# A change to a kernel

A Trainium2 kernel in raw Bass. Each change is traced through the code before it is run; then its result is given, and at the end why.

## The inputs

The reference program's inputs, by name, type and shape:

~~~text
x: float32 [8, 1024, 1024]
ctx_512: float32 [8, 64, 256]
L0_xattn_Wq: float32 [1024, 1024]
L0_xattn_Wkv_expand: float32 [2048, 256]
L0_xattn_Wout: float32 [1024, 1024]
L0_ffn_weight: bfloat16 [1024, 1024]
~~~

## The kernel

This version passes the check below. Parts that the changes do not touch are left out, as marked.

~~~python
from contextlib import ExitStack
import concourse.bass as bass
from concourse import mybir
F32 = mybir.dt.float32
F16 = mybir.dt.float16
BF16 = mybir.dt.bfloat16
U32 = mybir.dt.uint32
ALU = mybir.AluOpType
ACT = mybir.ActivationFunctionType
AX = mybir.AxisListType
ROWS_MAX = bass.bass_isa.ReduceOp.max
P = 128
HD = 64
# ... lines 14 to 29 left out
def xattn_ffn_kernel(nc, x, ctx, Wq, Wkv, Wout, Wffn, out):
    B, S, H = x.shape
    SK, L = ctx.shape[1:]
    NH = H // HD
    NP = NH // 2
    CT = H // P
    LT = L // P
    TB = S // P
    T = B * TB
    KEYS = B * SK
    HALF = 512
    REST = SK - 1
    RH = NH // 2 * REST
# ... lines 43 to 45 left out
    with ExitStack() as scope:
        def sb(name, shape, dt):
            return scope.enter_context(nc.sbuf_tensor(name, shape, dt))
        def sem(name):
            return scope.enter_context(nc.semaphore(name))
# ... lines 51 to 55 left out
        n_buf = sb("n_buf", [P, 2, NP, H], F16)
        k_rows = sb("k_rows", [P, 2, NP, SK], F16)
        v_rows = sb("v_rows", [P, 2, NP, SK], F16)
        w8_raw = sb("w8_raw", [P, CT, H], BF16)
        tile_space = sb("tile_space", [P, 13, H], F32)
# ... lines 61 to 73 left out
        xt_buf = [halves(i) for i in (5, 8)]
        pt_buf = [halves(i) for i in (10, 11)]
        xt_blocks = [blocks(i) for i in (5, 8)]
        pt_blocks = [blocks(i) for i in (10, 11)]
        ident = sb("ident", [P, P], F32)
# ... lines 79 to 84 stand in the diff
        to_f16 = sb("to_f16", [P, 4], F32)
        from_f16 = sb("from_f16", [P, 4], F32)
        score_scale = sb("score_scale", [P, 1], F32)
        out_scale = sb("out_scale", [P, 1], F32)
# ... lines 89 to 96 left out
        wait_carrier = sb("wait_carrier", [P, 1], F32)
# ... lines 98 to 106 left out
        quant_a, quant_b = quant_ab[:, 0:T], quant_ab[:, T:2 * T]
# ... lines 108 to 110 left out
        ps_all = scope.enter_context(nc.psum_tensor("ps_all", [P, 4 * H], F32))
        ps_s, ps_o, ps_x, ps_p = (ps_all[:, i * H:(i + 1) * H] for i in range(4))
# ... lines 113 to 116 left out
        wkv_f = tile_space[:, 8:12, :].rearrange("p a (b l) -> p (a b) l", l=L)
# ... lines 118 to 120 left out
        w8_flat = w8_raw[:].rearrange("p j c -> p (j c)").bitcast(F16)
        k_split = [w8_flat[:, i:i + 4096].rearrange("p (j k) -> p j k", k=KEYS) for i in (0, 4096)]
        V_SLOTS = (9, 10, 11, 2)
        v_split = [tile_space[:, i, :].bitcast(F16).rearrange("p (s j k) -> p s j k", s=2, k=KEYS) for i in V_SLOTS]
# ... lines 125 to 131 stand in the diff
        const_made = sem("const_made")
        got_ctx = sem("got_ctx")
        got_wkv = [sem(f"got_wkv{q}") for q in range(4)]
# ... lines 135 to 140 left out
        kv_read = sem("kv_read")
        peak_rows = sem("peak_rows")
        peak_turned = sem("peak_turned")
        peak_read = sem("peak_read")
        wout_sum = sem("wout_sum")
        wkv_sum = sem("wkv_sum")
        wout_hi = sem("wout_hi")
        wout_lo = sem("wout_lo")
# ... lines 149 to 171 left out
        grow_free = [sem("grow_free0"), sem("grow_free1")]
# ... lines 173 to 209 left out
        w8_read = sem("w8_read")
        quant_ready = sem("quant_ready")
        a_done = sem("a_done")
        got_x1 = [sem(f"got_x1_{i}") for i in range(16)]
        u_ready = sem("u_ready")
        v_ready = sem("v_ready")
        v_first = sem("v_first")
# ... lines 217 to 224 left out
        y_full = sem("y_full")
        y_ready = sem("y_ready")
# ... lines 227 to 237 stand in the diff
        flat_n = flat(n_buf)
        v_t, a_t = ([flat_n[:, i * 2048:(i + 1) * 2048].bitcast(F32) for i in (k, k + 1)] for k in (0, 2))
        r_t = [tile_space[:, 10, :].bitcast(BF16)[:, i * H:(i + 1) * H] for i in (0, 1)]
        rt_t = [tile_space[:, 11, :].bitcast(BF16)[:, i * H:(i + 1) * H] for i in (0, 1)]
        y_t = [tile_space[:, 12, :].bitcast(BF16)[:, i * H:(i + 1) * H] for i in (0, 1)]
        rows_buf, turned_buf = (wq_stack[:].rearrange("p h c -> p (h c)")[:, i:i + 4 * H].bitcast(BF16)
                                .rearrange("p (k c) -> p k c", k=4) for i in (0, 4 * H))
# ... lines 245 to 253 stand in the diff
            return kept_x1[t - KEPT] if isinstance(t, int) and t >= KEPT else x2[i]
        def tile_of(n, parity):
            return n if isinstance(n, int) and n < 2 else n + 1 if parity == 0 else n - 1
        y_ps = [ps_all[:, 0:H], ps_all[:, HALF:HALF + H]]
        r_ps = ps_all[:, 3 * HALF:4 * HALF].bitcast(BF16)
        u_ps = [ps_x, ps_p]
        ORDER0 = "soxsoxposxpos"
# ... lines 261 to 270 stand in the diff
        grow_ps = [ps_p, ps_x]
        AMAX_AT = {(1, 2): (0, 1), (1, 3): (2, 3), (1, 4): (4, 5), (1, 5): (6, 7)}
        QUANT_AT = {(3 + a // 2, 2 + a % 2 * 2): a for a in range(CT)}
# ... lines 274 to 306 left out
        def _(sp):
# ... lines 308 to 311 left out
            def load_wkv(q):
                sp.dma_start(wkv_f[:, 4 * q:4 * q + 4, :], wkv_rows[:, 4 * q:4 * q + 4, :]).then_inc(got_wkv[q], 16)
            def load_x(to, got, t, e):
                sp.dma_start(to[e], x_rows[bass.ds(t * P, P), :]).then_inc(got[e], 16)
# ... lines 316 to 337 left out
            def first_v(g2):
                part = slice(2 * g2, 2 * g2 + 2)
                sp.wait_ge(kv_read, 5 + g2)
                for s in range(2):
                    sp.dma_start(v_rows[:, s, part, :], v_split[g2][:, s, :, 0:SK]).then_inc(got_v, 16)
# ... lines 343 to 347 left out
            sp.wait_ge(kv_read, 4)
# ... lines 349 to 359 left out
            def next_k(b):
                sp.wait_ge(grow_full[1], uses(b - 1, 0, CT - 1) + 1)
                load_k(lambda s: kv_dram[s, :, 0:NP, bass.ds(b * SK, SK)])
            def next_v(b):
                sp.wait_ge(grow_full[1], uses(b - 1, 1, CT - 1) + 1)
# ... lines 365 to 393 left out
            def load_x1(t, i):
                sp.dma_start(x2[i], x1_dram[bass.ds(t * P, P), :]).then_inc(got_x1[i], 16)
            def store_out(t, i):
                sp.wait_ge(sum_ready, t + 1)
                sp.dma_start(out_rows[bass.ds(t * P, P), :], x2_at(t, i)).then_inc(out_stored[i], 16)
# ... lines 399 to 404 left out
            for e in range(2):
                sp.wait_ge(x1_stored[e], 16 * (KEPT // 2))
            sp.wait_ge(x1_done, KEPT)
# ... lines 408 to 434 left out
            for k in range(2):
                cols = slice((1 - k) * HALF, (2 - k) * HALF)
                sp.wait_ge(end_sum, k + 1)
                sp.dma_start(out_rows[(T - 1) * P:T * P, cols], kept_x1[TB - 1][:, cols]).then_inc(out_stored[X2 - 1], 16)
            for i in range(X2):
                sp.wait_ge(out_stored[i], 16 * (T // X2) + (16 if i == X2 - 1 else 0))
# ... lines 441 to 443 left out
        def _(pool):
            nc.gpsimd.memset(ident[:], 0.0).then_inc(const_made, 1)
            nc.gpsimd.memset(causal[:], 0.0).then_inc(const_made, 1)
            nc.gpsimd.memset(minus_half[:], -0.5).then_inc(const_made, 1)
            pool.wait_ge(const_made, 3)
            nc.gpsimd.affine_select(out=ident[:], in_=ident[:], compare_op=ALU.not_equal, fill=1.0, base=0,
                                    pattern=[[-1, P]], channel_multiplier=1).then_inc(const_made, 1)
            nc.gpsimd.affine_select(out=causal[:], in_=causal[:], compare_op=ALU.is_ge, fill=MASKED, base=0,
                                    pattern=[[-1, SK]], channel_multiplier=1).then_inc(const_made, 1)
# ... lines 453 to 458 stand in the diff
            with pool.Fori(0, T // 2) as j:
                inverse_deviation(2 * j, 0)
# ... lines 461 to 465 left out
            def add_y(t, i):
                pool.wait_ge(y_ready, t + 1)
                nc.gpsimd.tensor_tensor(x2_at(t, i), x2_at(t, i), y_t[i % 2], ALU.add).then_inc(sum_ready, 1)
# ... lines 469 to 474 left out
        def _(pe):
            use = [0]
            def next_slot():
# ... lines 478 to 480 left out
                if before in KV_USES:
                    pe.wait_ge(kv_read, KV_USES.index(before) + 1)
# ... lines 483 to 489 stand in the diff
                for a in range(KEYS // P):
                    mm = nc.tensor.transpose(to[:, (lt * 4 + a) * P:(lt * 4 + a + 1) * P],
                                             ctx_f[:, a, lt * P:(lt + 1) * P], ident[:])
            mm.then_inc(turned, 1)
            def turn_wkv(q):
                pe.wait_ge(got_wkv[q], 16)
                to = next_slot()
# ... lines 497 to 501 left out
            def expand(g2):
# ... lines 503 to 505 left out
                to = next_slot()
# ... lines 507 to 524 left out
            pe.wait_ge(peak_read, 1)
            expand(3)
            pe.wait_ge(kv_read, 1)
            turn_peaks(1)
            turn_wkv(2)
            pe.wait_ge(peak_read, 2)
# ... lines 531 to 536 left out
            pe.wait_ge(peak_read, 3)
            expand(6)
            expand(7)
            def make_m(ct, n, keys=lambda s, j: k_rows[:, s, j, :]):
                to = grow_ps[ct % 2]
                if not is_step(n, 0):
                    pe.wait_ge(grow_free[ct % 2], n)
                for j in range(NP):
                    for i, (ws, ks) in enumerate(PASSES):
                        for k, rows in enumerate((EVEN, ODD)):
                            h = 2 * j + k
                            mm = nc.tensor.matmul(to[:, place(h) * SK:(place(h) + 1) * SK],
                                                  wq_nat[ws][rows, j, ct * P:(ct + 1) * P], keys(ks, j)[rows],
                                                  start=(i == 0), stop=(i == len(PASSES) - 1))
# ... lines 551 to 557 stand in the diff
                pe.wait_ge(*WOUT_FREE[j])
                for a in range(CT):
                    mm = nc.tensor.transpose(WOUT_PS[j][:, a * P:(a + 1) * P], wout_f[:, a, j * P:(j + 1) * P], ident[:])
                mm.then_inc(wout_full, 1)
            def make_n_pair(b, m):
                if is_step(b, 0):
                    pe.wait_ge(wout_lo, (7, 7, 7, 8)[m])
                for k in range(2):
                    pe.wait_ge(grow_free[k], uses(b, 1, 2 * m + k))
                for i, (vs, ws) in enumerate(PASSES):
                    for half in range(2):
                        cols = slice(half * HALF, (half + 1) * HALF)
                        for q, j in enumerate((2 * m, 2 * m + 1)):
                            keys = (EVEN, ODD)[q]
                            for k, rows in enumerate((EVEN, ODD)):
                                mm = nc.tensor.matmul(grow_ps[k][keys, cols], v_rows[rows, vs, j, :],
                                                      wo_t[rows, ws, j, cols],
# ... lines 575 to 589 stand in the diff
                    weave(c + 1)
            def split_product(to, left, right, full, weave=lambda c: None, ready=lambda c: None, block=lambda c: c):
                for c in range(CT):
                    ready(c)
# ... lines 594 to 607 left out
            def turn_w8(a):
                pe.wait_ge(w8_ready, a + 1)
                if a >= 4:
                    pe.wait_ge(w8_read, a - 3)
                turn(w8_ps[a % 4], w8_raw[:, a, :], w8_full, ident_bf)
            def turn_last_p(s):
                if s == 0:
                    pe.wait_ge(w8_read, W8_EARLY)
                pe.wait_ge((p_hi, p_lo)[s], T)
                turn(last_p_ps[s], p_rows2[:, s, :], last_p_turned, ident_half)
            def step(b, tt, e, t):
# ... lines 619 to 623 left out
                if not known or t + 1 < T:
# ... lines 625 to 647 left out
                    def m_chunk(c):
                        if m_last:
                            pe.wait_ge(grow_free[c % 2], uses(b + 1, 0, c) + 1)
# ... lines 651 to 654 left out
                if b == 2 and is_step(tt, 5):
                    pe.wait_ge(w_amax_rows, 1)
                    nc.tensor.transpose(ps_x[:, 0:P], w_spread, ident[:]).then_inc(w_amax_turned, 1)
# ... lines 658 to 682 left out
                else:
                    def n_chunk(c):
                        if n_here:
                            pe.wait_ge(grow_free[c % 2], uses(b, 1, c) + 1)
                    if known and t == 0:
                        pe.wait_ge(wout_lo, CT)
# ... lines 689 to 694 left out
                    split_product(ps_o, pt_buf[e], n_buf, o_full, next_n, n_chunk, n_block)
            pe.wait_ge(wq_split, 4)
# ... lines 697 to 712 stand in the diff
            for a in range(W8_EARLY, CT):
                turn_w8(a)
            def turn_r(count, m, buf, first=False):
# ... lines 716 to 719 left out
            def linear(t, e, left, between=None):
                for k in range(2):
                    half = k ^ e
# ... lines 723 to 735 left out
            def linear_pair(q, i):
# ... lines 737 to 739 left out
                if known and k >= BY_DMA:
                    pe.wait_ge(evens_turned[i], (k - BY_DMA) // 4 * 16 + 16)
# ... lines 742 to 745 left out
                pe.wait_ge(rows_turned[i], q * 16 + 16 if i else q * 16)
                linear(t + 1, 1, turned_buf[:, i],
# ... lines 748 to 766 stand in the diff
            def copy_out(n, to):
                act.wait_ge(turned, n + 1)
                nc.scalar.activation(to, SLOTS0[n][:].rearrange("p (a k) -> p a k", a=2),
# ... lines 770 to 784 left out
            def sum_wout(a):
                act.wait_ge(got_wout[a // 2], 16)
                if a >= 2:
                    act.wait_ge(wout_sum, a - 1)
                nc.scalar.activation(unread[a % 2], wout_f[:, a, :], ACT.Abs, accum_out=peaks[:, a:a + 1]).then_inc(wout_sum, 1)
            def split_wout_hi(j):
                act.wait_ge(wout_full, j + 1)
                nc.scalar.activation(wo_t[:, 0, j, :], WOUT_PS[j][:], ACT.Copy, scale=to_f16[:, 2:3]).then_inc(wout_hi, 1)
# ... lines 793 to 796 left out
            def take_m(c, n):
                act.wait_ge(grow_full[c % 2], n + 1)
                nc.scalar.activation(keys_of(0, c), rest_of(grow_ps[c % 2][:]), ACT.Copy,
                                     scale=M_SCALE).then_inc(grow_hi[c % 2], 1)
            def x_high(t, e):
                act.wait_ge(xn_ready, t + 1)
                if not is_step(t, 0):
                    act.wait_ge(x_turned, 16 * t)
                nc.scalar.activation(x_rows2[:, 0, :], xn[e], ACT.Copy, scale=XN_SCALE).then_inc(x_hi, 1)
# ... lines 806 to 810 left out
            def exponentials(t):
                act.wait_ge(s_read, t + 1)
                nc.scalar.activation(ex, sub, ACT.Exp, scale=score_scale[:]).then_inc(exp_done, 1)
            def deviations(t, e):
                act.wait_ge(mean_ready, t + 1)
                nc.scalar.activation(dev[e], x1_at(t, e), ACT.Abs, bias=neg_mean[e][:]).then_inc(dev_ready, 1)
            def quotients(a, t):
# ... lines 818 to 821 left out
                nc.scalar.activation(sub, w8_raw[:, a, :], ACT.Copy, scale=small[:, 5:6]).then_inc(w_quot, 1)
            def w_magnitudes(a, t):
                act.wait_ge(w_value, a + 1)
                act.wait_ge(p_lo, t + 2)
                nc.scalar.activation(sub, ps_p[:], ACT.Abs, scale=ROUND_UNDER).then_inc(w_magnitude, 1)
            def copy_w8(a):
                act.wait_ge(w8_full, a + 1)
                nc.scalar.activation(w8_t[:, :, a * P:(a + 1) * P], w8_ps[a % 4].rearrange("p (c o) -> p c o", c=CT),
                                     ACT.Copy).then_inc(w8_read, 1)
            def step(b, tt, e, t):
                known = isinstance(t, int)
                last = known and t >= T - TB
                first = known and t == 0
                here = is_step(tt, 0)
                piece = QUANT_AT.get((b, tt))
                grow = is_step(tt, TB - 2) and not last
# ... lines 838 to 845 stand in the diff
                if not first:
                    deviations(t - 1, 1 - e)
                if grow:
                    grow_m(0)
                if here and not first:
                    grow_n(4)
                if piece is not None:
                    quotients(piece, t)
# ... lines 854 to 864 stand in the diff
                    grow_n(7)
                if grow:
                    grow_m(1)
                if last and 1 <= tt <= W8_EARLY:
# ... lines 869 to 891 left out
            x_high(0, 0)
            act.wait_ge(scales_made, 1)
            split_k_hi(0)
            split_k_hi(1)
# ... lines 896 to 901 stand in the diff
            copy_wkv(7, 2)
            copy_wkv(8, 3)
# ... lines 904 to 906 left out
            sum_wout(2)
            act.wait_ge(scales_made, 3)
            split_v_hi(0)
            split_wq_hi(3)
# ... lines 911 to 936 stand in the diff
                t, i = tile_of(n, e), tile_of(j, e) if isinstance(n, int) and n < 2 else j + 1 - 2 * e
                if not (isinstance(t, int) and t >= KEPT):
                    act.wait_ge(got_x1[i], (t - i) * (16 // X2) + 16)
                if not (isinstance(n, int) and n < 2):
                    act.wait_ge(r_ready, n - 1)
                nc.scalar.activation(u_ps[e], x2_at(t, i), ACT.Abs, bias=quant_b20[:, bass.ds(t, 1)],
# ... lines 943 to 950 stand in the diff
                act.wait_ge(y_full, t + 1)
                if not first:
# ... lines 953 to 976 stand in the diff
                    scaled(t, t % 2)
            act.wait_ge(sum_ready, T - 2)
            for k in range(2):
                cols = slice((1 - k) * HALF, (2 - k) * HALF)
# ... lines 981 to 984 left out
        def _(dve):
            steps = [0]
            def then(ins):
                steps[0] += 1
                ins.then_inc(dve_step, 1)
                dve.wait_ge(dve_step, steps[0])
# ... lines 991 to 997 left out
            def wkv_sums(q):
                dve.wait_ge(got_wkv[q], 16)
                then(nc.vector.tensor_reduce(hmax[:, 4 * q:4 * q + 4], wkv_f[:, 4 * q:4 * q + 4, :], AX.X, ALU.add,
                                             apply_absolute_value=True))
            def wq_peak(i):
                dve.wait_ge(got_wq[i], 16)
                then(nc.vector.tensor_reduce(small[:, 4 + i:5 + i], wq_f[:, 2 * i:2 * i + 2, :], AX.XY, ALU.max,
                                             apply_absolute_value=True))
# ... lines 1006 to 1011 left out
            def split_kv_lo(n, lo, hi, col):
                dve.wait_ge(kv_hi, KV_USES.index(n) + 1)
                nc.vector.scalar_tensor_tensor(out=lo, in0=SLOTS0[n][:].rearrange("p (a k) -> p a k", a=2),
                                               scalar=to_f16[:, col:col + 1], in1=hi, op0=ALU.mult,
                                               op1=ALU.subtract).then_inc(kv_read, 1)
# ... lines 1017 to 1021 left out
            def split_wout_lo(j):
                dve.wait_ge(wout_hi, j + 1)
                nc.vector.scalar_tensor_tensor(out=wo_t[:, 1, j, :], in0=WOUT_PS[j][:], scalar=to_f16[:, 2:3],
                                               in1=wo_t[:, 0, j, :], op0=ALU.mult,
                                               op1=ALU.subtract).then_inc(wout_lo, 1)
            def take_n(c, n):
                dve.wait_ge(grow_hi[c % 2], n + 1)
                nc.vector.scalar_tensor_tensor(out=n_buf[:, 1, n_block(c), :], in0=grow_ps[c % 2][:], scalar=N_SCALE,
                                               in1=n_buf[:, 0, n_block(c), :], op0=ALU.mult,
                                               op1=ALU.subtract).then_inc(grow_free[c % 2], 1)
            def take_m(c, n):
                dve.wait_ge(grow_hi[c % 2], n + 1)
                nc.vector.scalar_tensor_tensor(out=keys_of(1, c), in0=rest_of(grow_ps[c % 2][:]), scalar=M_SCALE,
                                               in1=keys_of(0, c), op0=ALU.mult,
                                               op1=ALU.subtract).then_inc(grow_free[c % 2], 1)
            def x_low(t, e):
                dve.wait_ge(x_hi, t + 1)
                nc.vector.scalar_tensor_tensor(out=x_rows2[:, 1, :], in0=xn[e], scalar=XN_SCALE, in1=x_rows2[:, 0, :],
                                               op0=ALU.mult, op1=ALU.subtract).then_inc(x_lo, 1)
            def p_low(t):
                dve.wait_ge(p_hi, t + 1)
                nc.vector.scalar_tensor_tensor(out=p_rows2[:, 1, :], in0=pr, scalar=P_SCALE, in1=p_rows2[:, 0, :],
                                               op0=ALU.mult, op1=ALU.subtract).then_inc(p_lo, 1)
            def variance(t, e):
                dve.wait_ge(got_xa[e], (t - e) * 8 + 16)
                for half in range(2):
                    nc.vector.bn_stats(stats_a[:, half, :], xa[e][:, half * HALF:(half + 1) * HALF]).then_inc(a_stats, 1)
# ... lines 1049 to 1052 left out
                nc.vector.tensor_scalar(veps[e][:], mv_a[e][:, 1:2], LN_EPS, None, ALU.add).then_inc(var_ready, 1)
            def normalise(t, e):
                dve.wait_ge(rstd_ready, t + 1)
                nc.vector.tensor_scalar(xn[e], xa[e], mv_a[e][:, 0:1], rstd[e][:], ALU.subtract,
                                        ALU.mult).then_inc(xn_ready, 1)
# ... lines 1058 to 1061 left out
            def mask_scores(t):
                dve.wait_ge(s_full, t + 1)
                for half in range(2):
                    bank = rest_scores[:, half]
                    mm = nc.vector.tensor_tensor(bank, bank, causal[:, 1:SK].unsqueeze(1).to_broadcast([P, NH // 2, REST]),
                                                 ALU.add)
                mm.then_inc(masked, 1)
            def maxima(t, masks=None):
                if masks is None:
                    dve.wait_ge(s_full, t + 1)
                else:
                    dve.wait_ge(masked, masks)
                nc.vector.tensor_reduce(by_bank(hmax[:]), rest_scores, AX.X, ALU.max).then_inc(max_done, 1)
                dve.wait_ge(max_done, t + 1)
                nc.vector.tensor_scalar(sub_heads[:, :, :, 0], by_bank(hmax[:]), -1.0, 0.0, ALU.mult,
                                        ALU.min).then_inc(key0_made, 1)
                dve.wait_ge(key0_made, t + 1)
                nc.vector.tensor_tensor(sub_heads[:, :, :, 1:SK], rest_scores,
                                        sub_heads[:, :, :, 0:1].to_broadcast([P, 2, NH // 2, REST]),
                                        ALU.add).then_inc(s_read, 1)
            def sums(t):
                dve.wait_ge(exp_done, t + 1)
                nc.vector.tensor_reduce(hsum[:], heads(ex), AX.X, ALU.add).then_inc(sum_done, 1)
            def probabilities(t):
# ... lines 1086 to 1088 left out
                nc.vector.tensor_tensor(heads(pr), heads(ex), across(hinv[:]), ALU.mult).then_inc(p_ready, 1)
            def residual(t, e, stored=True):
# ... lines 1091 to 1094 left out
                nc.vector.scalar_tensor_tensor(out=x1_at(t, e), in0=ps_o[:], scalar=out_scale[:], in1=xr[e], op0=ALU.mult,
                                               op1=ALU.add).then_inc(x1_ready, 1)
            def statistics(t, e):
                dve.wait_ge(x1_ready, t + 2)
                for half in range(2):
                    nc.vector.bn_stats(stats_b[:, half, :], x1_at(t, e)[:, half * HALF:(half + 1) * HALF]).then_inc(b_stats, 1)
# ... lines 1101 to 1104 left out
                nc.vector.tensor_scalar(neg_mean[e][:], mv_b[:, 0:1], -1.0, None, ALU.mult).then_inc(mean_ready, 1)
                nc.vector.tensor_copy(mean1[:, bass.ds(t, 1)], mv_b[:, 0:1]).then_inc(kept, 1)
                nc.vector.tensor_scalar(var1[:, bass.ds(t, 1)], mv_b[:, 1:2], LN_EPS, None, ALU.add).then_inc(kept, 1)
            def peak(t, e):
                dve.wait_ge(dev_ready, t + 1)
                nc.vector.tensor_reduce(peak1[:, bass.ds(t, 1)], dev[e], AX.X, ALU.max).then_inc(x1_done, 1)
# ... lines 1111 to 1123 left out
            def step(b, tt, e, t):
                known = isinstance(t, int)
                last = known and t >= T - TB
                ahead = not known or t + 2 < T
                here = is_step(tt, 0)
                grow_n = lambda c: take_n(c, uses(b, 1, c))
                grow_m = lambda c: take_m(c, uses(b + 1, 0, c))
                first = known and t == 0
# ... lines 1132 to 1136 left out
                if here and not first:
                    grow_n(2)
                    grow_n(3)
                if not first:
# ... lines 1141 to 1166 stand in the diff
                    w_values(piece)
# ... lines 1168 to 1174 stand in the diff
                    grow_n(6)
                    grow_n(7)
                if next_n:
# ... lines 1178 to 1186 stand in the diff
                if next_n:
                    take_n(1, uses(b + 1, 1, 1))
# ... lines 1189 to 1200 left out
                for a in AMAX_AT.get((b, tt), ()):
                    dve.wait_ge(got_w8, 32)
                    nc.vector.tensor_reduce(w_amax[:, a:a + 1], w8_raw[:, a, :], AX.X, ALU.max,
                                            apply_absolute_value=True).then_inc(w_amax_part, 1)
                if (b, tt) == (2, 0):
                    dve.wait_ge(w_amax_part, CT)
                    then(nc.vector.tensor_reduce(small[:, 0:1], w_amax[:], AX.X, ALU.max))
                    nc.vector.tensor_copy(w_spread, small[:, 0:1].to_broadcast([P, P])).then_inc(w_amax_rows, 1)
# ... lines 1209 to 1220 left out
            def spread_peaks(i, rows):
                nc.vector.tensor_copy(peak_spread[i].rearrange("p (k q) -> p k q", q=P),
                                      rows.unsqueeze(2).to_broadcast([P, 2 if i == 0 else 1, P])).then_inc(peak_rows, 1)
            def all_peaks(i, to):
                dve.wait_ge(peak_turned, i + 1)
                nc.vector.tensor_reduce(to, PEAK_PS[i].rearrange("p (k q) -> p k q", q=P), AX.X,
                                        ALU.max).then_inc(peak_read, 1)
                dve.wait_ge(peak_read, i + 1)
# ... lines 1229 to 1250 left out
            then(nc.vector.tensor_reduce(small[:, 13:14], small[:, 4:8], AX.X, ALU.max))
            spread_peaks(1, small[:, 13:14])
            split_k_lo(1)
            all_peaks(1, amax4_all[:, 0:1])
# ... lines 1255 to 1263 stand in the diff
            split_wq_lo(1)
            all_peaks(2, small[:, 14:15])
            then(nc.vector.tensor_tensor(amax4_all[:, 3:4], small[:, 10:11], small[:, 14:15], ALU.mult))
# ... lines 1267 to 1272 left out
            then(nc.vector.tensor_scalar(score_scale[:], from_f16[:, 0:1], from_f16[:, 1:2],
                                         1.0 / (M_SCALE * XN_SCALE * HD ** 0.5), ALU.mult, ALU.mult))
            take_m(0, 0)
            variance(1, 1)
# ... lines 1277 to 1300 stand in the diff
            probabilities(0)
            split_wout_lo(5)
# ... lines 1303 to 1309 left out
            for n, cols in enumerate(LAST_COLS):
                dve.wait_ge((o_part, o_part, o_full)[n], (1, 2, T)[n])
                nc.vector.scalar_tensor_tensor(out=kept_x1[TB - 1][:, cols], in0=LAST_PS[n][:, cols], scalar=out_scale[:],
                                               in1=xr[1][:, cols], op0=ALU.mult,
                                               op1=ALU.add).then_inc((end_step, end_step, x1_ready)[n], 1)
# ... lines 1315 to 1323 left out
            nc.vector.tensor_scalar(var1[:, T - 1:T], mv_b[:, 1:2], LN_EPS, None, ALU.add).then_inc(var1_ready, 1)
            nc.vector.tensor_copy(mean1[:, T - 1:T], mv_b[:, 0:1]).then_inc(kept, 1)
            dve.wait_ge(end_step, 8)
            nc.vector.tensor_reduce(edge[:, 0:1], edge[:, 0:3], AX.X, ALU.max).then_inc(end_step, 1)
            nc.vector.tensor_reduce(edge[:, 3:4], edge[:, 3:6], AX.X, ALU.min).then_inc(end_step, 1)
# ... lines 1329 to 1337 left out
            nc.vector.tensor_copy(spread, small[:, 2:3].to_broadcast([P, P])).then_inc(x_amax_rows, 1)
# ... lines 1339 to 1343 left out
            then(nc.vector.tensor_scalar(quant_a[:], rstd1[:], small[:, 7:8], None, ALU.mult))
            then(nc.vector.scalar_tensor_tensor(out=quant_b[:], in0=mean1[:], scalar=-1.0, in1=quant_a[:], op0=ALU.mult,
                                                op1=ALU.mult))
# ... lines 1347 to 1363 stand in the diff
                dve.wait_ge(a_done, n + 1)
                nc.vector.scalar_tensor_tensor(out=to, in0=u_ps[e], scalar=ROUND_LEAST, in1=a_t[e], op0=ALU.max,
# ... lines 1366 to 1369 left out
                    dve.wait_ge(y_full, tiles_done)
                nc.vector.tensor_copy(rt_t[buf], r_ps).then_inc(rt_ready, 1)
# ... lines 1372 to 1380 stand in the diff
            rounded(2, 0, rows_buf[:, 1])
            shifted(3, 1)
            dve.wait_ge(r_full, 1)
            rounded(3, 1, r_t[0])
            def quantise_pair(q, i):
                k = q * 4 + i
                by_dma = isinstance(k, int) and k + 1 >= BY_DMA
                shifted(2 * k + 2, 0)
                if not (isinstance(k, int) and k >= BY_DMA):
                    copy_rt(k + 1, (i + 1) % 2, {1: 1, 2: 2}[k] if isinstance(k, int) and k < 3 else 2 * k - 3)
# ... lines 1391 to 1396 stand in the diff
                        dve.wait_ge(evens_turned[(i + 1) % 4], (k + 1 - BY_DMA) // 4 * 16)
                    rounded(2 * k + 3, 1, even_rows[:, (i + 1) % 4])
                else:
                    dve.wait_ge(r_full, k + 1)
# ... lines 1401 to 1410 stand in the diff
                dve.wait_ge(y_part, k + 1)
                nc.vector.tensor_tensor(kept_x1[TB - 1][:, cols], kept_x1[TB - 1][:, cols], y_t[1][:, cols],
                                        ALU.add).then_inc(end_sum, 1)
# ... lines 1414 to 1432 left out
~~~

## The check

Each version is built for the chip and then run in the instruction-level simulator with its race detector on. The run must end, and the outputs must be finite and agree with the reference within bounds. A version can fail by a data race, a semaphore race, a deadlock, NaN or inf, wrong values, a read of memory that it has not written, or a refusal by the build. The simulator fills memory that was never written with NaN and refuses most reads of bytes that still belong to an earlier tile.

## Change 1, to the kernel above

~~~diff
--- before.py
+++ after.py
@@ -79,6 +79,7 @@
         ident_bf = sb("ident_bf", [P, P], BF16)
         ident_half = sb("ident_half", [P, P], F16)
         causal = sb("causal", [P, SK], F32)
+        causal_bf = sb("causal_bf", [P, SK], BF16)
         minus_half = sb("minus_half", [P, T], F32)
         peaks = sb("peaks", [P, 10], F32)
         amax4_all = sb("amax4_all", [P, 4], F32)
@@ -125,7 +126,7 @@
         wq_nat = [wq_stack[:].rearrange("p (j e) c -> p e j c", e=2)[:, s] for s in (0, 1)]
         peak_spread = [tile_space[:, 6, 0:2 * P], tile_space[:, 6, 2 * P:3 * P], tile_space[:, 6, 3 * P:4 * P],
                        tile_space[:, 3, 0:P]]
-        PEAK_PS = [ps_p[:, 0:2 * P], ps_s[:, 0:P], ps_o[:, 0:P], ps_o[:, 0:P]]
+        PEAK_PS = [ps_p[:, 0:2 * P], ps_s[:, 0:P], ps_o[:, 0:P], ps_p[:, 0:P]]
         unread = [tile_space[:, i, :] for i in (12, 7)]
         NG = 2 * NP
         EVEN, ODD = slice(0, HD), slice(HD, P)
@@ -227,11 +228,12 @@
         sum_ready = sem("sum_ready")
         out_stored = [sem(f"out_stored{i}") for i in range(16)]
         w8_t = wo_t[:, 0].bitcast(BF16)
-        w8_ps = [to[:, i:i + HALF].bitcast(BF16) for i in (0, HALF) for to in (ps_p, ps_x)]
+        w8_ps = [to[:, i:i + HALF].bitcast(BF16) for to, i in ((ps_p, 0), (ps_x, 0), (ps_x, HALF), (ps_p, HALF))]
         last_p_ps = [to[:, 0:HALF].bitcast(F16) for to in (ps_x, ps_p)]
         LAST_COLS = (slice(0, HALF), slice(HALF, HALF + HALF // 2), slice(HALF + HALF // 2, H))
         LAST_PS = (ps_s, ps_s, ps_o)
         W8_EARLY = 2
+        GAP_MATMULS, TURN_MATMULS = 21, 3
         X2 = 16
         x2_m = flat(m_buf).bitcast(F32).rearrange("p (i h) -> p i h", h=H)
         x2 = [x2_m[:, i, :] for i in range(8)] + [tile_space[:, i, :] for i in range(8)]
@@ -245,9 +247,11 @@
         KEPT = T - TB
         kept_x1 = [wq_stack[:].rearrange("p h c -> p (h c)")[:, i * 2 * H:(i + 1) * 2 * H].bitcast(F32) for i in range(4, 8)] + [
             wo_t[:, 1].rearrange("p j c -> p (j c)")[:, i * 2 * H:(i + 1) * 2 * H].bitcast(F32) for i in range(4)]
-        BY_DMA = 22
+        BY_DMA = 24
         even_rows, even_turned = (flat_n[:, i:i + 4 * H].bitcast(BF16).rearrange("p (k c) -> p k c", k=4)
                                   for i in (8 * H, 12 * H))
+        def late_odd(n):
+            return isinstance(n, int) and n % 2 == 1 and n >= 2 * BY_DMA
         def x1_at(t, e):
             return kept_x1[t - KEPT] if isinstance(t, int) and t >= KEPT else x1[e]
         def x2_at(t, i):
@@ -261,10 +265,10 @@
         SLOTS0 = [(ps_s, ps_o, ps_x, ps_p)["soxp".index(k)] for k in ORDER0]
         EARLIER0 = [max((m for m in range(n) if ORDER0[m] == ORDER0[n]), default=None) for n in range(13)]
         KV_USES = (3, 4, 5, 6, 9, 10, 11, 12)
-        PEAKS_AT = 2
+        PEAKS_AT = 4
         WOUT_PS = [(ps_o, ps_p, ps_x)[i] for i in (0, 1, 2, 0, 1, 2, 1, 0)]
-        WOUT_AT = {1: 3, 2: 4, 3: 5, 4: 6, 5: 7}
-        FIRST_PAIR_AT, SECOND_PAIR_AT = 6, 8
+        WOUT_AT = {1: 4, 2: 5, 3: 6, 4: 7}
+        FIRST_PAIR_AT, SECOND_PAIR_AT = 5, 8
         def is_step(tt, n):
             return isinstance(tt, int) and tt == n
         QUAD = CT // 2
@@ -453,6 +457,7 @@
             pool.wait_ge(const_made, 5)
             nc.gpsimd.tensor_copy(ident_bf[:], ident[:]).then_inc(const_made, 1)
             nc.gpsimd.tensor_copy(ident_half[:], ident[:]).then_inc(const_made, 1)
+            nc.gpsimd.tensor_copy(causal_bf[:], causal[:]).then_inc(const_made, 1)
             def inverse_deviation(t, e):
                 pool.wait_ge(var_ready, t + 1)
                 nc.gpsimd.tensor_tensor(rstd[e][:], veps[e][:], minus_half[:, 0:1], ALU.pow).then_inc(rstd_ready, 1)
@@ -483,7 +488,7 @@
                 elif before is not None:
                     pe.wait_ge(turned_read, sum(k not in KV_USES for k in range(before + 1)))
                 return SLOTS0[n]
-            pe.wait_ge(const_made, 7)
+            pe.wait_ge(const_made, 8)
             pe.wait_ge(got_ctx, 16)
             to = next_slot()
             for lt in range(LT):
@@ -551,7 +556,7 @@
                 mm.then_inc(grow_full[ct % 2], 1)
             def first_m(ct):
                 make_m(ct, ct // 2, lambda s, j: k_split[s][:, j, 0:SK])
-            WOUT_FREE = ((peak_read, 4), (grow_free[0], 4), (grow_free[1], 4), (wout_lo, 1), (wout_lo, 2),
+            WOUT_FREE = ((kv_read, 7), (grow_free[0], 4), (grow_free[1], 4), (wout_lo, 1), (wout_lo, 2),
                          (wout_lo, 3), (wout_lo, 5), (wout_lo, 4))
             def turn_wout(j):
                 pe.wait_ge(got_wout[3], 16)
@@ -575,15 +580,20 @@
                                                       start=(i == 0), stop=(i == len(PASSES) - 1))
                                 if i == len(PASSES) - 1 and half == 1 and q == 1:
                                     mm.then_inc(grow_full[k], 1)
-            def scores(left, weave=lambda c: None, ready=lambda c: None):
+            def scores(left, weave=lambda c: None, ready=lambda c: None, mask=False):
                 for c in range(CT):
                     ready(c)
+                    if mask and c == 0:
+                        for half in range(2):
+                            nc.tensor.matmul(ps_s[:, half * HALF:half * HALF + RH], ident_bf[:],
+                                             causal_bf[:, 1:SK].unsqueeze(1).to_broadcast([P, NH // 2, REST]),
+                                             start=True, stop=False)
                     for i, (ls, rs) in enumerate(PASSES):
                         for half in range(2):
                             mm = nc.tensor.matmul(ps_s[:, half * HALF:half * HALF + RH],
                                                   left[:, ls, c * P:(c + 1) * P],
                                                   m_buf[:, rs, c, half * RH:(half + 1) * RH],
-                                                  start=(c == 0 and i == 0),
+                                                  start=(c == 0 and i == 0 and not mask),
                                                   stop=(c == CT - 1 and i == len(PASSES) - 1))
                     if c == CT - 1:
                         mm.then_inc(s_full, 1)
@@ -697,16 +707,20 @@
             pe.wait_ge(kv_read, 6)
             for c in range(2):
                 first_m(c)
+            turn_wout(0)
             pe.wait_ge(x_turned, 16)
             pe.wait_ge(kv_read, 8)
             def first_chunk(c):
                 pe.wait_ge(grow_free[c % 2], c // 2 + 1)
-                if c + 2 < CT:
-                    first_m(c + 2)
                 if c == PEAKS_AT:
                     turn_peaks(3)
-            scores(xt_buf[0], ready=first_chunk)
-            for j in range(3):
+                elif c + 2 < CT:
+                    if c == PEAKS_AT + 1:
+                        pe.wait_ge(peak_read, 4)
+                        first_m(c + 1)
+                    first_m(c + 2)
+            scores(xt_buf[0], ready=first_chunk, mask=True)
+            for j in range(1, 4):
                 turn_wout(j)
             for b in range(B):
                 batch(pe, b, step, unroll=(b == B - 1))
@@ -748,19 +762,24 @@
                        None if known and k + 1 >= BY_DMA else lambda: turn_r(t + 4, k + 2, i % 2))
             pe.wait_ge(x_amax_rows, 1)
             nc.tensor.transpose(ps_o[:, 0:P], spread, ident[:]).then_inc(x_amax_turned, 1)
-            pe.wait_ge(w8_read, CT)
+            def run_on(n, to):
+                for k in range(n):
+                    nc.tensor.matmul(to, ident_bf[:], w8_raw[:, k % CT, 0:HALF], start=True, stop=True)
+            run_on(GAP_MATMULS, ps_all[:, 3 * HALF:4 * HALF])
             pe.wait_ge(x1_ready, T + 1)
             turn_r(1, 0, 0, True)
+            run_on(TURN_MATMULS, ps_all[:, 0:HALF])
+            pe.wait_ge(w8_read, CT)
             pe.wait_ge(rt_ready, 1)
             linear(0, 0, rt_t[0], lambda: turn_r(2, 1, 1))
             pe.wait_ge(rt_ready, 2)
             linear(1, 1, rt_t[1], lambda: turn_r(4, 2, 0))
             for i in range(1, 4):
                 linear_pair(0, i)
-            with pe.Fori(1, BY_DMA // 4) as q:
+            with pe.Fori(1, (BY_DMA - 1) // 4) as q:
                 for i in range(4):
                     linear_pair(q, i)
-            for k in range(BY_DMA // 4 * 4, T // 2):
+            for k in range((BY_DMA - 1) // 4 * 4, T // 2):
                 linear_pair(k // 4, k % 4)
         @block.scalar
         def _(act):
@@ -838,8 +857,8 @@
                 grow_n = lambda c: take_n(c, uses(b, 1, c))
                 grow_m = lambda c: take_m(c, uses(b + 1, 0, c))
                 if first:
-                    grow_n(0)
-                    grow_n(1)
+                    for c in range(4):
+                        grow_n(c)
                 if here and not first:
                     grow_n(2)
                     grow_n(3)
@@ -854,11 +873,9 @@
                 if not known or t + 2 < T:
                     x_high(t + 2, e)
                 if first:
-                    grow_n(2)
-                    grow_n(3)
-                    exponentials(1)
                     for c in range(4, CT):
                         grow_n(c)
+                    exponentials(1)
                 elif here:
                     grow_n(5)
                     grow_n(6)
@@ -896,6 +913,8 @@
             act.wait_ge(got_wkv[2], 16)
             nc.scalar.activation(tile_space[:, 8, :], tile_space[:, 10, :], ACT.Abs, accum_out=peaks[:, 8:9]).then_inc(wkv_sum, 1)
             split_k_hi(2)
+            act.wait_ge(got_wkv[3], 16)
+            nc.scalar.activation(tile_space[:, 9, :], tile_space[:, 11, :], ACT.Abs, accum_out=peaks[:, 9:10]).then_inc(wkv_sum, 1)
             split_k_hi(3)
             sum_wout(0)
             sum_wout(1)
@@ -911,26 +930,27 @@
             split_v_hi(1)
             sum_wout(3)
             split_v_hi(2)
-            sum_wout(4)
             split_v_hi(3)
-            for c in range(3):
+            for c in range(4):
                 take_m(c, c // 2)
-                sum_wout(5 + c)
-            x_high(1, 1)
-            for c in range(3, CT):
+                if c == 3:
+                    x_high(1, 1)
+                sum_wout(4 + c)
+            for c in range(4, CT):
                 take_m(c, c // 2)
             act.wait_ge(scales_made, 4)
             split_wout_hi(0)
             split_wout_hi(1)
+            split_wout_hi(2)
             exponentials(0)
-            for j in range(2, 6):
+            for j in range(3, 6):
                 split_wout_hi(j)
             p_high(0)
             split_wout_hi(6)
             split_wout_hi(7)
             for b in range(B):
                 batch(act, b, step, unroll=True)
-            for a in range(W8_EARLY, CT):
+            for a in range(W8_EARLY, CT - 1):
                 copy_w8(a)
             def magnitudes(n, j):
                 e = j % 2
@@ -943,8 +963,11 @@
                                      scale=quant_a20[:, bass.ds(t, 1)]).then_inc(u_ready, 1)
             def values(n, j):
                 e = j % 2
-                t, i = tile_of(n, e), j + 1 - 2 * e
-                act.wait_ge(a_done, n - 1)
+                if isinstance(n, int) and n == 1:
+                    t, i = 1, 1
+                else:
+                    t, i = tile_of(n, e), j + 1 - 2 * e
+                    act.wait_ge(a_done, n - 1)
                 nc.scalar.activation(v_t[e], x2_at(t, i), ACT.Identity, bias=quant_b[:, bass.ds(t, 1)],
                                      scale=quant_a[:, bass.ds(t, 1)]).then_inc(v_ready, 1)
             def scaled(t, e, first=False):
@@ -953,24 +976,28 @@
                     act.wait_ge(sum_ready, t - 1)
                 nc.scalar.activation(y_t[e], y_ps[e], ACT.Copy, scale=small[:, 8:9]).then_inc(y_ready, 1)
             AHEAD = 5
-            act.wait_ge(w8_read, CT)
+            act.wait_ge(w8_read, CT - 1)
             act.wait_ge(quant_ready, 2)
             for t in range(AHEAD):
+                if t == 1:
+                    copy_w8(CT - 1)
+                    act.wait_ge(w8_read, CT)
                 magnitudes(t, t)
-                if t >= 2:
+                if t >= 1:
                     values(t, t)
             act.wait_ge(quant_ready, 3)
             def step2(t, i, first=False):
                 ahead = (i + AHEAD) % X2
                 scaled(t, i % 2, first)
                 magnitudes(t + AHEAD, ahead)
-                values(t + AHEAD, ahead)
+                if not late_odd(t + AHEAD):
+                    values(t + AHEAD, ahead)
             for t in range(2):
                 step2(t, t, True)
-            with act.Fori(0, T // X2 - 1) as q:
+            with act.Fori(0, T // X2 - 2) as q:
                 for i in range(2, 2 + X2):
                     step2(q * X2 + i, i % X2)
-            for t in range(T - X2 + 2, T):
+            for t in range(T - 2 * X2 + 2, T):
                 if t + AHEAD < T:
                     step2(t, t % X2)
                 elif t < T - 1:
@@ -1141,26 +1168,29 @@
                     statistics(t - 1, 1 - e)
                 if ahead:
                     variance(t + 2, e)
+                if first:
+                    grow_n(0)
+                    grow_n(1)
                 if not first:
                     peak(t - 1, 1 - e)
                 if ahead:
                     normalise(t + 2, e)
+                if first:
+                    grow_n(2)
+                    grow_n(3)
                 if grow:
                     grow_m(0)
                 if here and not first:
                     grow_n(4)
                     grow_n(5)
-                if first:
-                    grow_n(0)
-                    grow_n(1)
                 if ahead:
                     x_low(t + 2, e)
                 if first:
-                    grow_n(2)
-                    grow_n(3)
-                    maxima(1)
                     grow_n(4)
                     grow_n(5)
+                    maxima(1)
+                    grow_n(6)
+                    grow_n(7)
                 if grow:
                     grow_m(1)
                 if piece is not None:
@@ -1168,7 +1198,7 @@
                 if not known or t + 1 < T:
                     if is_step(tt, TB - 1):
                         mask_scores(t + 1)
-                        maxima(t + 1, masks=b + 2)
+                        maxima(t + 1, masks=b + 1)
                     elif not first:
                         maxima(t + 1)
                 if here and not first:
@@ -1178,9 +1208,6 @@
                     take_n(0, uses(b + 1, 1, 0))
                 if not known or t + 1 < T:
                     sums(t + 1)
-                if first:
-                    grow_n(6)
-                    grow_n(7)
                 if grow:
                     grow_m(2)
                     grow_m(3)
@@ -1255,9 +1282,7 @@
             powers(slice(0, 1), 2)
             split_k_lo(2)
             split_k_lo(3)
-            dve.wait_ge(got_wkv[3], 16)
-            then(nc.vector.tensor_reduce(peaks[:, 9:10], wkv_f[:, 12:16, :], AX.XY, ALU.add, apply_absolute_value=True))
-            dve.wait_ge(wkv_sum, 1)
+            dve.wait_ge(wkv_sum, 2)
             then(nc.vector.tensor_reduce(small[:, 12:13], peaks[:, 8:10], AX.X, ALU.max))
             spread_peaks(2, small[:, 12:13])
             split_wq_lo(0)
@@ -1277,24 +1302,25 @@
             take_m(1, 0)
             normalise(1, 1)
             take_m(2, 1)
+            take_m(3, 1)
             dve.wait_ge(wout_sum, CT)
             then(nc.vector.tensor_reduce(small[:, 15:16], peaks[:, 0:8], AX.X, ALU.max))
             spread_peaks(3, small[:, 15:16])
             x_low(1, 1)
-            take_m(3, 1)
             take_m(4, 2)
             all_peaks(3, amax4_all[:, 2:3])
+            take_m(5, 2)
             powers(slice(2, 3), 4)
-            for c in range(5, CT):
-                take_m(c, c // 2)
+            take_m(6, 3)
+            take_m(7, 3)
             then(nc.vector.tensor_scalar(out_scale[:], from_f16[:, 2:3], from_f16[:, 3:4],
                                          1.0 / (N_SCALE * P_SCALE), ALU.mult, ALU.mult))
             nc.vector.memset(wait_carrier[:], 0.0).then_inc(x1_ready, 1)
+            split_wout_lo(0)
             dve.wait_ge(kv_stored, 128)
-            mask_scores(0)
-            maxima(0, masks=1)
-            for j in range(3):
-                split_wout_lo(j)
+            maxima(0)
+            split_wout_lo(1)
+            split_wout_lo(2)
             sums(0)
             split_wout_lo(3)
             split_wout_lo(4)
@@ -1347,17 +1373,19 @@
             nc.vector.tensor_scalar(quant_a20, quant_a[:], ROUND_UNDER, None, ALU.mult).then_inc(quant_ready, 1)
             nc.vector.tensor_scalar(quant_b20, quant_b[:], ROUND_UNDER, None, ALU.mult).then_inc(quant_ready, 1)
             nc.vector.tensor_scalar(small[:, 8:9], small[:, 6:7], small[:, 4:5], None, ALU.mult).then_inc(quant_ready, 1)
-            def first_values(t):
-                dve.wait_ge(got_x1[t], 16)
-                nc.vector.tensor_scalar(v_t[t], x2[t], quant_a[:, t:t + 1], quant_b[:, t:t + 1], ALU.mult,
+            def first_values(t, e=0):
+                if t < KEPT:
+                    dve.wait_ge(got_x1[t % X2], t // X2 * 16 + 16)
+                nc.vector.tensor_scalar(v_t[e], x2_at(t, t % X2), quant_a[:, t:t + 1], quant_b[:, t:t + 1], ALU.mult,
                                         ALU.add).then_inc(v_first, 1)
             def shifted(t, e, first=False):
+                dve.wait_ge(u_ready, t + 1)
                 if first:
-                    dve.wait_ge(u_ready, t + 1)
-                    dve.wait_ge(v_first, t + 1)
+                    dve.wait_ge(v_first, 1)
+                elif late_odd(t):
+                    dve.wait_ge(v_first, 2 + (t - 2 * BY_DMA) // 2)
                 else:
-                    dve.wait_ge(u_ready, t + 1)
-                    dve.wait_ge(v_ready, t - 1)
+                    dve.wait_ge(v_ready, t - (t - 2 * BY_DMA) // 2 if isinstance(t, int) and t >= 2 * BY_DMA else t)
                 nc.vector.scalar_tensor_tensor(out=a_t[e], in0=u_ps[e], scalar=ROUND_LEAST, in1=v_t[e], op0=ALU.max,
                                                op1=ALU.add).then_inc(a_done, 1)
             def rounded(n, e, to):
@@ -1372,9 +1400,8 @@
             first_values(0)
             shifted(0, 0, True)
             rounded(0, 0, r_t[0])
-            first_values(1)
             copy_rt(0, 0)
-            shifted(1, 1, True)
+            shifted(1, 1)
             rounded(1, 1, r_t[1])
             shifted(2, 0)
             copy_rt(1, 1)
@@ -1391,6 +1418,8 @@
                 if not (isinstance(k, int) and k < 4):
                     dve.wait_ge(rows_turned[(i + 1) % 4], q * 16)
                 rounded(2 * k + 2, 0, rows_buf[:, (i + 1) % 4])
+                if by_dma:
+                    first_values(2 * k + 2, 1)
                 shifted(2 * k + 3, 1)
                 if by_dma:
                     if k + 1 >= BY_DMA + 4:
@@ -1401,10 +1430,10 @@
                     rounded(2 * k + 3, 1, r_t[i % 2])
             for i in range(1, 4):
                 quantise_pair(0, i)
-            with dve.Fori(1, BY_DMA // 4) as q:
+            with dve.Fori(1, (BY_DMA - 1) // 4) as q:
                 for i in range(4):
                     quantise_pair(q, i)
-            for k in range(BY_DMA // 4 * 4, T // 2 - 1):
+            for k in range((BY_DMA - 1) // 4 * 4, T // 2 - 1):
                 quantise_pair(k // 4, k % 4)
             for k in range(2):
                 cols = slice((1 - k) * HALF, (2 - k) * HALF)
~~~

### Trace

1. Hunks in order.
- `causal_bf`: new SBUF, 128 bytes per partition.
- `PEAK_PS[3]` moves from ps_o to ps_p.
- `w8_ps` entries 2 and 3 swap; `GAP_MATMULS, TURN_MATMULS` are new.
- `BY_DMA` 22 to 24, and `late_odd`.
- `PEAKS_AT`, `WOUT_AT` and `FIRST_PAIR_AT` change.
- Pool makes `causal_bf`; PE waits for `const_made` 8.
- `WOUT_FREE[0]` becomes `(kv_read, 7)`.
- `scores` can add the mask on PE.
- The PE prologue is reordered; `run_on` writes banks 3 and 0; the loop bounds change.
- ACT: the `grow_n` order, a second `wkv_sum` through slot 9, `sum_wout` order, late `copy_w8(7)`, `values(1)`, late odd values dropped.
- DVE: matching orders, `masks=b + 1`, `first_values` for late odd tiles.

2. Sizes. Eight blocks of KEYS make 4096, so KEYS=512. PSUM holds 4*H fp32, so H=1024 and CT=8. The kept list gives TB=8, and B=8, SK=64, T=64, REST=63, RH=504. Banks: ps_s 0-1, ps_o 2-3, ps_x 4-5, ps_p 6-7. The SBUF total cannot be formed from the printed lines; growth is 128 bytes.

3. Mask matmul. Are its operands written and legal? `causal_bf` is copied after `pool.wait_ge(const_made, 5)`, hence after both selects, and PE waits for 8. Both operands are bf16 in SBUF. The broadcast gives 8*63=504 columns in one bank, starting at 2 bytes, which is element aligned. It sets `start=True`. The first data matmul has `start=(c == 0 and i == 0 and not mask)`, false, so by the Trainium skill's PSUM page it accumulates where the bit is set, over the same 504 columns. ident.T times causal is causal. MASKED is not printed; unmasked entries are 0. ps_s last held slot 12, whose reader is covered by `kv_read` 8.

4. Mask count. `mask_scores(0)` is gone, so the call at tt=7 of batch 0 is the first increment, and `masks=b + 1` asks 1. Batch 6 asks 7 after seven increments. `maxima(0)` waits for `s_full` 1. Closed.

5. Peak in ps_p against m chunks. Before scores: m0, m1. c=0 issues m2, c=1 m3, c=2 m4, c=3 m5. c=4 waits `grow_free[0]` 3, so m4 has been read from ps_p, then turns peaks and skips m6. c=5 waits `grow_free[1]` 3 and `peak_read` 4, then issues m6 and m7. All eight are made. DVE runs m3, spread, x_low, m4, `all_peaks(3)`, m5: PE needs only m4 for the peak and m5 after it, so no cycle. ACT supplies `wout_sum` 8 after m3 and `x_high(1, 1)`, which needs `normalise(1, 1)`, earlier on DVE.

6. `turn_wout(0)` into ps_o. Slot 11 is the last 'o' use, index 6 in KV_USES, so `kv_read` 7 covers it; peak 2 was read by `peak_read` 3. It now waits for `got_wout[3]` earlier; the SP lines for that load are left out. Reuse: j=3 waits `wout_lo` 1, given by `split_wout_lo(0)` before `maxima(0)`. j=1 and 2 wait for `grow_free` 4. j=4 waits 2, j=5 waits 3, j=6 waits 5, j=7 waits 4, each the count of the previous reader of that slot.

7. Does the wout order deadlock? ACT does hi0, hi1, hi2, exponentials(0). DVE does lo0, maxima(0), lo1, lo2, sums(0), lo3, lo4. hi2 needs turn 2, which needs only m7 read. Turn 6 needs lo4, which needs hi4 and turn 4, which needs lo1. ACT reaches hi6 only after p_high(0), whose inputs do not need turn 6. No cycle.

8. First step. ACT: n0-n3, x_high(2), n4-n7, exponentials(1). DVE: n0, n1, normalise(2), n2, n3, x_low(2), n4, n5, maxima(1), n6, n7. x_high(2) needs normalise(2), which comes after only n0 and n1. Pair 3 needs n4 and n5 freed, before maxima(1); maxima(1) needs only s_full 2. exponentials(1) precedes sums(1). The weave lines of PE's step are left out, but a woven pair waits on nothing later than these.

9. Slot 9 as scratch. It holds wkv quarter 1. Could ACT overwrite it while PE or DVE reads? ACT is past `scales_made` 1 and K splits of expansions that PE issued after that turn; the K weights' sums feed the first scale. `split_v_hi(0)` writes slot 9 later on ACT, after `scales_made` 3, which needs `wkv_sum` 2. DVE reads `peaks[:, 8:10]` after that 2. The place of SP's `load_wkv(3)` is not printed.

10. w8 banks. a=7 now sits in bank 7. ACT waits `w8_read` 7 and writes u_ps[0], banks 4-5, where a=6 and a=5 were copied. `copy_w8(7)` and `w8_read` 8 precede `magnitudes(1, 1)` into ps_p. PE waits for 8 before linear(0), the first reader of w8_t. a=2 now uses bank 5, whose N chunks were freed long before.

11. `run_on`. The first writes bank 3, which `LAST_PS[2]` used. DVE read it before `x_amax_rows`, which PE awaits. DVE then reads bank 2, banks 4-5, and bank 3 only after `r_full`, so there is no bank collision. `turn_r` overwrites bank 3 on the same queue. Three more go to bank 0, whose reads ended with the last residual, and linear follows in PE order. w8_raw was ready for all eight turns. The results are never read.

12. Loop bounds. (24-1)//4=5, so PE and DVE loop q=1..4 and unroll from k=20; k=23 is known when `by_dma` first holds. PE turns index 24 at k=22 and stops at k=23; DVE's last `copy_rt` is k=23, index 24. Pairs 24-27 wait 16, 28-31 wait 32. SP's matching lines are left out. ACT: q=0,1 covers t=2..33, then 34..63.

13. Values counts. ACT makes n=1..48, then even n. shifted(47) waits 47, shifted(48) 48, shifted(50) 49, shifted(62) 55; counts made are the same. For k=23 `first_values(48, 1)` raises `v_first` to 2; shifted(49) waits 2; shifted(63) waits 9 after nine. Tile: `tile_of(49, 1)`=48, matching. Load wait: 48//16*16+16=64, equal to ACT's. Tiles 56 up are kept.

14. Is v_t[1] raced? The last ACT writer is n=47, awaited by DVE's shifted(47), and its a_done was awaited by rounded(47). values(1) precedes any reader and needs no a_done. values(3) waits a_done 2. Pool's add_y to tile 48 comes only through rounded(49), the matmul and y_ready. Closed.

15. Weighing. No printed line yields a fault. The riskiest new access is the late `first_values` into v_t[1] with its changed counts, closed by `dve.wait_ge(v_first, 2 + (t - 2 * BY_DMA) // 2)` and the matching v_ready count. The residual risk is in the unseen SP waits and the SBUF total. The forecast is a pass.

Verdict before the run: it passes the check (chance of passing: 82 in 100).

### Result

The version passed the check. It also gave the right result on a Trainium2 chip.

## Why change 1 passed

A near version failed with a data race:

~~~text
RaceCondition: Single-core race (core 0)
READ(n_buf) without proper synchronization with prior op WRITE(n_buf) which is Activation instruction #590, but this READ is only synchronized with Activation instructions through #589.
Prior Instruction I-13179 : ACT Activation out=[dt.float32@n_buf_set:[[8192, 128], [1, 1024]]] in=[dt.float32@m_buf_set+3072:[[8192, 128], [1, 1024]], dt.float32@quant_ab_set:R[Activation_tmp_13175][[128, 128], [1, 1]], dt.float32@quant_ab_set:R[Activation_tmp_13177][[128, 128], [1, 1]], 0] func=ActivationFunctionType.Identity  update:S[v_ready]++1
[cut]
~~~

From that version to this one:

~~~diff
--- before.py
+++ after.py
@@ -777,8 +777,8 @@
             for i in range(1, 4):
                 linear_pair(0, i)
-            with pe.Fori(1, BY_DMA // 4) as q:
+            with pe.Fori(1, (BY_DMA - 1) // 4) as q:
                 for i in range(4):
                     linear_pair(q, i)
-            for k in range(BY_DMA // 4 * 4, T // 2):
+            for k in range((BY_DMA - 1) // 4 * 4, T // 2):
                 linear_pair(k // 4, k % 4)
         @block.scalar
@@ -995,8 +995,8 @@
             for t in range(2):
                 step2(t, t, True)
-            with act.Fori(0, T // X2 - 1) as q:
+            with act.Fori(0, T // X2 - 2) as q:
                 for i in range(2, 2 + X2):
                     step2(q * X2 + i, i % X2)
-            for t in range(T - X2 + 2, T):
+            for t in range(T - 2 * X2 + 2, T):
                 if t + AHEAD < T:
                     step2(t, t % X2)
@@ -1431,8 +1431,8 @@
             for i in range(1, 4):
                 quantise_pair(0, i)
-            with dve.Fori(1, BY_DMA // 4) as q:
+            with dve.Fori(1, (BY_DMA - 1) // 4) as q:
                 for i in range(4):
                     quantise_pair(q, i)
-            for k in range(BY_DMA // 4 * 4, T // 2 - 1):
+            for k in range((BY_DMA - 1) // 4 * 4, T // 2 - 1):
                 quantise_pair(k // 4, k % 4)
             for k in range(2):
~~~

The riskiest part is a count split in two by a Python test. From tile 49 on, DVE makes the odd tiles' values and ACT skips them, but `late_odd` is true only when `isinstance(n, int)`. In these loops a tile number from the `Fori` is not an int.

Here `act.Fori(0, T // X2 - 2)` covers t = 2 to 33, so it prepares tiles up to 38. All later tiles have known numbers. ACT therefore makes values for 1 to 48, then for even tiles only. Tile 50 is the 49th increment, and `shifted(50)` waits for 50 - (50 - 48)//2 = 49.

In the near version the ACT loop ran to t = 49 and prepared tiles up to 54, so tile 49 was made too and tile 50 became increment 50. The message names an ACT Identity write from `m_buf_set+3072`, which is x2 slot 3. With an even n that slot means j = 2, so n is 2, 18, 34 or 50 (for n = 50, `tile_of` gives tile 51; the numbers here are n). The register offsets rule out n = 2, and only n = 50 has a wait that is one short. The reader is likely `shifted(50)`, whose wait for 49 was one short: "only synchronized with Activation instructions through #589".

The DVE bound `(BY_DMA - 1) // 4` likewise leaves k = 23 known, so `first_values(48, 1)` runs. Without it `v_first` would be one short of the 3 that `shifted(51)` awaits. The rule that a wait on `v_ready` must count the increment of the values that it guards comes from the code and the message.

The trace in hindsight. The forecast was right. Steps 12 and 13 decided it. They found DVE unrolled from k = 20, ACT unrolled from t = 34, 55 values from ACT against the wait of `shifted(62)`, and nine `v_first` increments against the wait of `shifted(63)`. Recounted, these agree.

Step 8 rested on unseen weave lines, step 9 on the unseen place of `load_wkv(3)` and on which sums feed the first scale, and steps 6 and 12 on unseen SP lines. Step 2 left the SBUF total open. The pass settles that the space suffices, and that the simulator found no race or hang in those places. The separate chip run gave the right result.

To carry over. When work moves between engines for some iterations by a test on a Python int, run each engine's dynamic loop to its last trip, look-ahead included, and check that no affected iteration still has a symbolic index. Then recount every semaphore wait past the switch.
